# A change to a kernel

A Trainium2 kernel in Tile. Each change is traced through the code before it is run; then its result is given, and at the end why.

## The reference

~~~python
import numpy as np
import jax
import jax.numpy as jnp
def _softmax(x, axis=-1):
    return jax.nn.softmax(x, axis=axis)
def _gelu(x):
    return jax.nn.gelu(x, approximate=True)
def _silu(x):
    return jax.nn.silu(x)
def _sigmoid(x):
    return jax.nn.sigmoid(x)
def _layernorm(x, axis=-1, eps=1e-05):
    m = jnp.mean(x, axis=axis, keepdims=True)
    v = jnp.var(x, axis=axis, keepdims=True)
    return (x - m) / jnp.sqrt(v + eps)
def _scatter_add(tgt, idx, src, axis=0):
    return tgt.at[idx].add(src)
def _segment_sum(src, seg, n):
    return jax.ops.segment_sum(src, seg, n)
kernel_name = 'mk_gnn_preln_d1_gnn_r8_e6f850'
def setup_inputs(seed: int=0):
    np.random.seed(seed)
    _w = jnp.asarray
    def _rec_inputs():
        import jax
        import jax.numpy as jnp
        _gk = jax.random.key(seed)
        x = -0.000202 + 1 * jax.random.normal(jax.random.fold_in(_gk, 1), (12500, 128), jnp.float32)
        _s = jax.random.randint(jax.random.fold_in(_gk, 2), (200000,), 0, 12500, jnp.int32)
        _d = jax.random.randint(jax.random.fold_in(_gk, 3), (200000,), 0, 12500, jnp.int32)
        _loop = jnp.arange(12500, dtype=jnp.int32)
        src = jnp.concatenate([_s, _d, _loop])
        dst = jnp.concatenate([_d, _s, _loop])
        _o = jnp.argsort(dst, stable=True)
        src = src[_o]
        dst = dst[_o]
        edge_attr_20 = -8.62073e-06 + 0.999901 * jax.random.normal(jax.random.fold_in(_gk, 12), (412500, 20), jnp.float32)
        edge_weight = jax.random.uniform(jax.random.fold_in(_gk, 13), (412500,), jnp.float32, 0.0, 0.999999)
        return (x, src, dst, edge_attr_20, edge_weight)
    x, src, dst, edge_attr_20, edge_weight = _rec_inputs()
    def _L0_gnn_setup():
        import jax, jax.numpy as jnp
        import numpy as np
        N_ATOMS = 6250
        N_EDGES = 200000
        N_ATOM_BASIS = 128
        N_RBF = 20
        N_FILTERS = 128
        LOG2 = 0.6931471805599453
        def ssp(x):
            return jax.nn.softplus(x) - LOG2
        key = jax.random.key(seed)
        ks = jax.random.split(key, 16)
        x = jax.random.normal(ks[0], (N_ATOMS, N_ATOM_BASIS), dtype=jnp.float32)
        f_ij = jax.random.normal(ks[1], (N_EDGES, N_RBF), dtype=jnp.float32)
        rcut_ij = jax.random.uniform(ks[2], (N_EDGES,), dtype=jnp.float32)
        idx_i = jnp.sort(jax.random.randint(ks[3], (N_EDGES,), 0, N_ATOMS))
        idx_j = jax.random.randint(ks[4], (N_EDGES,), 0, N_ATOMS)
        s = lambda fi: 1.0 / np.sqrt(fi)
        W_in2f = jax.random.normal(ks[5], (N_ATOM_BASIS, N_FILTERS), dtype=jnp.float32) * s(N_ATOM_BASIS)
        W_f1 = jax.random.normal(ks[6], (N_RBF, N_FILTERS), dtype=jnp.float32) * s(N_RBF)
        b_f1 = jnp.zeros((N_FILTERS,), dtype=jnp.float32)
        W_f2 = jax.random.normal(ks[7], (N_FILTERS, N_FILTERS), dtype=jnp.float32) * s(N_FILTERS)
        b_f2 = jnp.zeros((N_FILTERS,), dtype=jnp.float32)
        W_o1 = jax.random.normal(ks[8], (N_FILTERS, N_ATOM_BASIS), dtype=jnp.float32) * s(N_FILTERS)
        b_o1 = jnp.zeros((N_ATOM_BASIS,), dtype=jnp.float32)
        W_o2 = jax.random.normal(ks[9], (N_ATOM_BASIS, N_ATOM_BASIS), dtype=jnp.float32) * s(N_ATOM_BASIS)
        b_o2 = jnp.zeros((N_ATOM_BASIS,), dtype=jnp.float32)
        return {'x': x, 'f_ij': f_ij, 'rcut_ij': rcut_ij, 'idx_i': idx_i, 'idx_j': idx_j, 'W_in2f': W_in2f, 'W_f1': W_f1, 'b_f1': b_f1, 'W_f2': W_f2, 'b_f2': b_f2, 'W_o1': W_o1, 'b_o1': b_o1, 'W_o2': W_o2, 'b_o2': b_o2}
    _L0_gnn_all = _L0_gnn_setup()
    _L0_gnn_in = {k: v for k, v in _L0_gnn_all.items() if k in ('W_in2f', 'W_f1', 'b_f1', 'W_f2', 'b_f2', 'W_o1', 'b_o1', 'W_o2', 'b_o2')}
    del _L0_gnn_all
    return {'x': x, 'src': src, 'dst': dst, 'edge_attr_20': edge_attr_20, 'edge_weight': edge_weight, 'L0_gnn_W_in2f': _L0_gnn_in['W_in2f'], 'L0_gnn_W_f1': _L0_gnn_in['W_f1'], 'L0_gnn_b_f1': _L0_gnn_in['b_f1'], 'L0_gnn_W_f2': _L0_gnn_in['W_f2'], 'L0_gnn_b_f2': _L0_gnn_in['b_f2'], 'L0_gnn_W_o1': _L0_gnn_in['W_o1'], 'L0_gnn_b_o1': _L0_gnn_in['b_o1'], 'L0_gnn_W_o2': _L0_gnn_in['W_o2'], 'L0_gnn_b_o2': _L0_gnn_in['b_o2']}
def reference(x, src, dst, edge_attr_20, edge_weight, L0_gnn_W_in2f, L0_gnn_W_f1, L0_gnn_b_f1, L0_gnn_W_f2, L0_gnn_b_f2, L0_gnn_W_o1, L0_gnn_b_o1, L0_gnn_W_o2, L0_gnn_b_o2):
    import jax
    import jax.numpy as jnp
    def _L0_gnn_ref(x, f_ij, rcut_ij, idx_i, idx_j, W_in2f, W_f1, b_f1, W_f2, b_f2, W_o1, b_o1, W_o2, b_o2):
        import jax, jax.numpy as jnp
        import numpy as np
        N_ATOMS = 6250
        N_EDGES = 200000
        N_ATOM_BASIS = 128
        N_RBF = 20
        N_FILTERS = 128
        LOG2 = 0.6931471805599453
        def ssp(x):
            return jax.nn.softplus(x) - LOG2
        h = x @ W_in2f
        Wij = ssp(f_ij @ W_f1 + b_f1) @ W_f2 + b_f2
        Wij = Wij * rcut_ij[:, None]
        x_ij = h[idx_j] * Wij
        agg = jax.ops.segment_sum(x_ij, idx_i, num_segments=h.shape[0])
        out = ssp(agg @ W_o1 + b_o1) @ W_o2 + b_o2
        return out
    h = jnp.maximum(_layernorm(x, axis=-1), 0.0)
    x = x + _L0_gnn_ref(h, edge_attr_20, edge_weight, src, dst, L0_gnn_W_in2f, L0_gnn_W_f1, L0_gnn_b_f1, L0_gnn_W_f2, L0_gnn_b_f2, L0_gnn_W_o1, L0_gnn_b_o1, L0_gnn_W_o2, L0_gnn_b_o2)
    return x
~~~

## The kernel

This version passes the check below. Parts that the changes do not touch are left out, as marked.

~~~python
from contextlib import ExitStack
import concourse.bass as bass
import concourse.tile as tile
from concourse import mybir
from concourse.ap import dram_disjoint_views
from concourse.masks import make_identity
from concourse._compat import with_exitstack
F32 = mybir.dt.float32
BF16 = mybir.dt.bfloat16
F16 = mybir.dt.float16
I32 = mybir.dt.int32
AF = mybir.ActivationFunctionType
ALU = mybir.AluOpType
PSUM = bass.MemoryType.PSUM
P = 128
TG = 16
CH = 512
NCHUNK = TG * P // CH
QT = CH // P
SEGS = (88, 40, 30, 14, 14, 8, 8)
XK = 300
RW = P + 1
VIEWS = 16
BG = 8
ZR = 8
ZN = 1
WR = 32
UT = 6
BIG = float(1 << 11)
EPS = 1e-5
FIRST = 64
DIRECT = 6
LONE = 3
NEAR = 2 * P
def ceil_div(a, b):
    return -(-a // b)
# ... lines 37 to 57 left out
):
    nc = tc.nc
    N, D = x.shape
    NG, _, RBF, _ = f_t.shape
    NT = NG * TG
    assert D == P and src_t.shape == (P, NT)
    NTILE = ceil_div(N, P)
    SUMT = ceil_div(N + P, P)
    parts = next(n for n in range(3, SUMT + 1) if SUMT % n == 0)
    const = ctx.enter_context(tc.tile_pool(name="const", bufs=1))
    NBLK = NTILE
    NFLAG = 6 * len(SEGS) + 11
    QB = QT * NBLK
    assert sum(SEGS) == NG
    NCH = ceil_div(n_edges, CH)
    class Segment:
        def __init__(self, k):
            self.g0 = sum(SEGS[:k])
            self.c0 = self.g0 * NCHUNK
            self.c1 = min((self.g0 + SEGS[k]) * NCHUNK, NCH)
            own = [c * CH * N // n_edges for c in (self.c0, self.c1)]
            self.b0 = max(0, own[0] - P // 2) // (P * BG) * BG
# ... lines 80 to 82 left out
            def low(m):
                return max(0, int(m - 5 * m ** 0.5)) // ZR * ZR
            self.low = low(mean)
            self.low_last = low(mean * (N % P or P) / P)
            self.rows = self.row(NBLK)
            self.table = tc.dram_tile([self.rows, RW], F32, name=f"slots{k}")
            self.views = dram_disjoint_views(self.table[:, :], VIEWS + 1)
            self.clears = []
            self.cleared = self.c0 + (self.c1 - self.c0) // 2 if k == 0 else self.c0
        def tiles(self, b):
            return self.T + (self.b0 <= b < self.b1)
        def row(self, b):
            return (b * self.T + min(max(b - self.b0, 0), self.b1 - self.b0)) * P
    def sbuf(name, shape, dtype=F32):
        return const.tile(shape, dtype, name=name)
    def spread(t, n):
        return t[:, None, :].to_broadcast([t.shape[0], n, P])
    QN = QT * P
    NQ = ceil_div(N, QN)
    NC = NG * NCHUNK
    NPART = ceil_div(NC, P)
    WP = 3 * WR
# ... lines 105 to 109 left out
    for c in range(NC):
        n = c * CH * N // n_edges
        table_of.append(0 if n < QN - NEAR - P else min(n // QN, NQ - 1) + 1)
    ident = sbuf("ident", [P, P])
    eps = sbuf("eps", [P, 1])
# ... lines 115 to 122 left out
    before = sbuf("before", [P, P])
# ... lines 124 to 127 left out
    after = sbuf("after", [P, P], F16)
# ... lines 129 to 140 left out
    ln = ctx.enter_context(tc.tile_pool(name="ln", bufs=2))
    state = ctx.enter_context(tc.tile_pool(name="state", bufs=1))
    early_room = state.tile([P, NTILE * P], F32, name="early_room", tag="agg")
# ... lines 144 to 147 left out
    rows_at = NPART * CH * 3 // 2 + CH
    assert DIRECT < NPART
    dst_near = early_room[:, CH:(DIRECT + 1) * CH].bitcast(I32).rearrange("p (k e) -> p k e", e=CH)
    heads = [slice(0, FIRST), slice(FIRST, NC)]
    shifts = [sbuf(f"shift{i}", [1, h.stop - h.start], I32) for i, h in enumerate(heads)]
    def early_row(k):
        return early_room[0:1, rows_at + k * NC:rows_at + (k + 1) * NC]
    first = early_row(0).bitcast(I32)
    base, last_w, strays, kept_in = (early_row(k) for k in range(1, 5))
    def load_x(q):
        n = min(QT, NTILE - q * QT)
        full = min(n, N // P - q * QT)
        xb = ln.tile([P, QT, P], F32, name="xb")
        i0 = int(q == 0)
        if full < n:
            nc.vector.memset(xb[:, full:n, :], 0.0)
            nc.sync.dma_start(xb[:N % P, full, :], x[q * QN + full * P:N, :])
        if full:
            nc.sync.dma_start(xb[:, i0:full, :], x[q * QN + i0 * P:q * QN + full * P, :]
                              .rearrange("(c p) f -> p c f", p=P))
        return xb
    def near_load(a, b):
        nc.sync.dma_start(dst_near[:, a:b, :],
                          dst_c[a:b, :][None, :, :].to_broadcast([P, b - a, CH]))
    def near_check():
        row = dst_near[0:1, :, :].rearrange("p k e -> p (k e)")
        over = early_row(5)[:, 1:2]
        for i, op in enumerate((ALU.max, ALU.min)):
            nc.vector.tensor_reduce(over, row, axis=mybir.AxisListType.X, op=op)
            nc.vector.tensor_scalar(bad[:, NFLAG - 4 - i:NFLAG - 3 - i], over,
                                    float(P - 1) if i == 0 else 0.0, None,
                                    op0=ALU.is_gt if i == 0 else ALU.is_lt)
            yield
    def first_load(i):
        h = heads[i]
        nc.sync.dma_start(first[:, h], dst_c[h, 0:1].rearrange("c o -> o c"))
    def bounds(i, engine):
        h = heads[i]
        c0 = h.start
        while c0 < h.stop:
            t = table_of[c0]
            c1 = next((c for c in range(c0, h.stop) if table_of[c] != t), h.stop)
            engine.memset(base[:, c0:c1], float(tables[t][0]))
            engine.memset(last_w[:, c0:c1], float(tables[t][1] - WR))
            c0 = c1
            yield
    def shift(i):
        h = heads[i]
        nc.vector.tensor_sub(strays[:, h], first[:, h], base[:, h])
        nc.vector.tensor_scalar(kept_in[:, h], strays[:, h], 0.0, None, op0=ALU.max)
        nc.vector.tensor_tensor(kept_in[:, h], kept_in[:, h], last_w[:, h], op=ALU.min)
        nc.vector.tensor_copy(shifts[i], kept_in[:, h])
        nc.vector.tensor_tensor(strays[:, h], strays[:, h], kept_in[:, h], op=ALU.not_equal)
        nc.vector.tensor_reduce(bad[:, NFLAG - 1 - i:NFLAG - i], strays[:, h],
                                axis=mybir.AxisListType.X, op=ALU.max)
    def part_load(k):
        c0, n = parts_c[k]
        nc.sync.dma_start(dc[k][:n, :], dst_c[c0:c0 + n, :])
    def relative(k):
        n = parts_c[k][1]
        d0 = ln.tile([P, 1], F32, name="d0")
        nc.vector.tensor_copy(d0[:n, :], dc[k][:n, 0:1])
        nc.vector.tensor_scalar(rel[:n, k, :], dc[k][:n, :], d0[:n, :], None, op0=ALU.subtract)
    def rel_store(k):
        c0, n = parts_c[k]
        nc.sync.dma_start(rel_d[c0:c0 + n, :], rel[:n, k, :])
    def ranges(psum):
        ends = ln.tile([P, 2, NPART], F32, name="ends", bufs=1)
# ... lines 216 to 224 left out
        worst = ln.tile([P, 1], F32, name="worst_rel", bufs=1)
        nc.vector.tensor_reduce(worst, ends, axis=mybir.AxisListType.XY, op=ALU.max)
        nbad = psum.tile([P, QT, P], F32, name="nbad", tag="acc")[:1, 0, :1]
        nc.tensor.matmul(nbad, worst, ones, start=True, stop=True)
        nc.vector.tensor_copy(bad[:, NFLAG - 3:NFLAG - 2], nbad)
    def constants():
# ... lines 231 to 251 left out
        part_load(0)
        near_load(3, DIRECT)
        make_identity(nc, ident)
        for _ in bounds(0, nc.gpsimd):
# ... lines 256 to 277 left out
        for t in range(QT):
            nc.vector.memset(turn[:, :, t:t + 1], -1.0 if t % 2 else 1.0)
        nc.vector.tensor_scalar(prow_i, prow_i, 7, None, op0=ALU.logical_shift_right)
        nc.vector.tensor_copy(prow, prow_i)
        nc.vector.scalar_tensor_tensor(after, ident, BIG, after, op0=ALU.mult, op1=ALU.add)
        nc.vector.tensor_scalar(rest_of, after, -1.0, 1.0, op0=ALU.mult, op1=ALU.add)
    def biases(psum):
        nc.vector.tensor_scalar(nbf1, bf1, -1.0, None, op0=ALU.mult)
        b12 = psum.tile([P, QT, P], F32, name="b12", tag="v", bufs=3)[:, 0, :]
        nc.tensor.matmul(b12, bf1.to_broadcast([P, P]), wf2, start=True, stop=True)
        nc.vector.tensor_add(bf12, b12, bf2)
    def late_loads():
        nc.sync.dma_start(wo1, w_o1)
        nc.sync.dma_start(wo2, w_o2)
        nc.sync.dma_start(bo1, b_o1[:, None])
        nc.sync.dma_start(bo2, b_o2[None, :].to_broadcast([P, P]))
    def late_biases(psum):
        nc.vector.tensor_scalar(nbo1, bo1, -1.0, None, op0=ALU.mult)
        b12 = psum.tile([P, QT, P], F32, name="b12_out", tag="acc")[:, 0, :]
        nc.tensor.matmul(b12, bo1.to_broadcast([P, P]), wo2, start=True, stop=True)
        nc.vector.tensor_add(bo2, b12, bo2)
    early = {}
    quads = []
    def make_h(q, psum, first=False):
        n = min(QT, NTILE - q * QT)
        i0 = int(q == 0)
        if first:
            i0, n = 0, 1
        xb = x_first if first else early.pop(q, None)
        if xb is None:
            xb = load_x(q)
            for _ in range(3):
                yield
        st = ln.tile([P, QT, 6], F32, name="st")
        mv = ln.tile([P, QT, 2], F32, name="mv")
# ... lines 313 to 315 left out
        rs = ln.tile([P, QT], F32, name="rs")
# ... lines 317 to 319 left out
        ve = ln.tile([P, QT], F32, name="ve")
        nc.vector.tensor_scalar(ve[:, i0:n], mv[:, i0:n, 1], EPS, -0.5, op0=ALU.add, op1=ALU.mult)
        r2 = ln.tile([P, QT], F32, name="r2")
# ... lines 323 to 330 left out
        xps = psum.tile([P, QT, P], F32, name="xps", tag="acc")
        for i in range(i0, n):
            nc.tensor.transpose(xps[:, i, :], xb[:, i, :], ident)
        xT = ln.tile([P, QT, P], F32, name="xT")
        nc.scalar.activation(xT[:, i0:n, :], xps[:, i0:n, :], AF.Relu)
        yield
        hps = psum.tile([P, QT, P], F32, name="hps", tag="acc")
        for i in range(i0, n):
            nc.tensor.matmul(hps[:, i, :], xT[:, i, :], win, start=True, stop=True)
        hb = hb_first if first else ln.tile([P, QT, 3, P], BF16, name="hb")
        nc.scalar.activation(hb[:, i0:n, 0, :], hps[:, i0:n, :], AF.Copy)
        yield
        left = ln.tile([P, QT, P], F32, name="left")
# ... lines 344 to 346 left out
        nc.vector.tensor_sub(hb[:, i0:n, 2, :], left[:, i0:n, :], hb[:, i0:n, 1, :])
        for (b, rows), table in zip(tables, h3_t):
            lo = max(i0, max(0, b - q * QN) // P)
            hi = min(n, (b + rows - q * QN) // P)
            if lo < hi:
                r = q * QN + lo * P - b
                nc.sync.dma_start(
                    table[r:r + (hi - lo) * P, :].rearrange("(c p) f -> p c f", p=P),
                    hb[:, lo:hi, :, :].rearrange("p c k f -> p c (k f)"))
                if b + rows == QN and not first:
                    kept["first"] = True
                    yield
            if q == NQ - 1:
                for r in range(NTILE * P - b, rows, P):
                    if r >= 0:
                        nc.sync.dma_start(table[r:r + P, :], none)
# ... lines 363 to 366 left out
    def softplus_parts(a, r, z, bias):
        nc.scalar.activation(a, z, AF.Abs, bias=bias)
        nc.scalar.activation(r, z, AF.Relu, bias=bias)
    def softplus_end(a, r):
        softplus_logs(a)
        nc.vector.tensor_add(r, r, a)
    def softplus_logs(a):
        nc.scalar.activation(a, a, AF.Exp, scale=-1.0)
        nc.scalar.activation(a, a, AF.Ln, bias=half, scale=0.5)
    def x_pieces(t0, n):
        n0 = t0 * P
        full = min(n, N // P - t0)
        rest = N - n0 - full * P if full < n else 0
        pieces = []
        if full:
            pieces.append((P, slice(0, full), slice(n0, n0 + full * P)))
        if rest:
            pieces.append((rest, slice(full, n), slice(n0 + full * P, N)))
        return pieces
    def x_load(xo, pieces):
        for p, cs, rows in pieces:
            nc.sync.dma_start(xo[:p, cs, :], x[rows, :].rearrange("(c p) f -> p c f", p=p))
    def x_bias(xo, pieces):
        for p, cs, rows in pieces:
            xi = xo[:p, cs, :]
            nc.vector.tensor_add(xi, xi, spread(bo2[:p, :], xi.shape[1]))
    def finish(t0, n, sT, quad, psum, z, xo=None, bank=("v", 3)):
        pieces = x_pieces(t0, n)
        if xo is None:
            xo = quad.tile([P, QT, P], F32, name="xo", bufs=6)
# ... lines 397 to 400 left out
        a_n = quad.tile([P, 2, CH], F32, name="a_out", tag="a", bufs=2)[:, 0, :n * P]
        r_n = quad.tile([P, 2, CH], F32, name="r_out", tag="r", bufs=3)[:, 0, :n * P]
# ... lines 403 to 407 left out
        v = psum.tile([P, QT, P], F32, name="v_out", tag=bank[0], bufs=bank[1])
        for i in range(n):
            nc.tensor.matmul(v[:, i, :], r_n[:, i * P:(i + 1) * P], wo2, start=True, stop=True)
        yield
        for p, cs, rows in pieces:
            xi = xo[:p, cs, :]
            nc.vector.tensor_add(xi, xi, v[:p, cs, :])
        yield
        for p, cs, rows in pieces:
            nc.sync.dma_start(out[rows, :].rearrange("(c p) f -> p c f", p=p), xo[:p, cs, :])
    def anyway(edge, quad, psum):
        none = edge.tile([P, SUMT // parts * P], F32, name="none", bufs=1)
        nc.vector.memset(none, 0.0)
        rows = sums[:, :].rearrange("(p a c) f -> a p (c f)", p=P, a=parts)
        for a in range(parts):
            nc.sync.dma_start(rows[a], none)
        with tc.For_i(0, NG, 1) as g:
            f = edge.tile([P, CH], F32, name="f")
# ... lines 426 to 429 left out
            for name, t in (("src", src_t), ("dst", dst_t)):
                e = edge.tile([P, TG], I32, name=name)
                nc.sync.dma_start(e, t[:, bass.ds(g * TG, TG)])
                ends.append(e)
            rcut = edge.tile([P, TG], F32, name="rcut")
            nc.sync.dma_start(rcut, rcut_t[:, bass.ds(g * TG, TG)])
            src = edge.tile([P, TG], F32, name="src_f")
            nc.vector.tensor_copy(src, ends[0])
            a = edge.tile([P, NCHUNK, CH], F32, name="a")
            r = edge.tile([P, NCHUNK, CH], F32, name="r")
            for c in range(NCHUNK):
                z = psum.tile([P, 2, CH], F32, name="z")[:, 0, :]
# ... lines 442 to 445 left out
            count = edge.tile([P, TG], F32, name="count")
            other = edge.tile([P, TG], F32, name="other")
            row = edge.tile([P, TG], I32, name="row")
            for t in range(TG):
                c, i = divmod(t, QT)
                nodes = psum.tile([P, P], F32, name="nodes")
                nc.tensor.transpose(nodes, src[:, t:t + 1].to_broadcast([P, P]), ident)
                same = quad.tile([P, P], F32, name="same")
                nc.vector.tensor_scalar(same, nodes, src[:, t:t + 1], rcut[:, t:t + 1],
                                        op0=ALU.is_equal, op1=ALU.mult)
                mark = quad.tile([P, P], F32, name="mark")
# ... lines 457 to 465 left out
                near = quad.tile([P, 3, P], BF16, name="near")
# ... lines 467 to 469 left out
                v = psum.tile([P, P], F32, name="v", bufs=3)
                nc.tensor.matmul(v, r[:, c, i * P:(i + 1) * P], wf2, start=True, stop=True)
                hg = quad.tile([P, P], F32, name="hg")
                nc.vector.tensor_add(hg, near[:, 1, :], near[:, 2, :])
                nc.vector.tensor_add(hg, hg, near[:, 0, :])
                m = quad.tile([P, P], F32, name="m")
                nc.vector.tensor_add(m, v, bf2)
                nc.vector.tensor_mul(m, m, hg)
                acc = psum.tile([P, P], F32, name="acc")
                nc.tensor.matmul(acc, same, m, start=True, stop=True)
                o = quad.tile([P, P], F32, name="o")
# ... lines 481 to 484 left out
        for t0 in range(0, NTILE, QT):
            n = min(QT, NTILE - t0)
            o = quad.tile([P, QT, P], F32, name="s_out")
            nc.sync.dma_start(o[:, :n, :], sums[t0 * P:(t0 + n) * P, :].rearrange("(c p) f -> p c f", p=P))
            tps = psum.tile([P, QT, P], F32, name="t_out", tag="nodes")
            for i in range(n):
                nc.tensor.transpose(tps[:, i, :], o[:, i, :], ident)
            sT = quad.tile([P, QT, P], F32, name="sT")
            nc.scalar.activation(sT[:, :n, :], tps[:, :n, :], AF.Copy)
            z = psum.tile([P, 2, CH], F32, name="z_out", tag="z")[:, 0, :]
            for _ in finish(t0, n, sT[:, :n, :].rearrange("p c f -> p (c f)"), quad, psum, z):
                pass
    with tc.tile_pool(name="edge", bufs=2) as edge, tc.tile_pool(
        name="quad", bufs=3
    ) as quad, tc.tile_pool(name="psum", bufs=1, space=PSUM) as psum, tc.tile_pool(name="state_ps", bufs=1, space=PSUM) as state_ps:
        NB = 2
        SB = 8
        kept = {}
        free = state_ps.tile([P, CH], F32, name="free")[:, :QB]
        free_v = free.rearrange("p (t b) -> p t b", b=NBLK)
        count_ps = state_ps.tile([P, P], F32, name="count_ps")
        def clear(seg):
            todo = []
            def put(b, e, low):
                half = seg.tiles(b) * P // 2
                v = seg.views[VIEWS][seg.row(b):seg.row(e), :].rearrange(
                    "(r c) f -> r (c f)", c=half)
                for q in range(0, 2 * (e - b), P):
                    n = min(P, 2 * (e - b) - q)
                    for r in range(low, half - low, ZN * ZR):
                        w = min(ZN * ZR, half - low - r)
                        todo.append((
                            v[q:q + n, r * RW:(r + w) * RW].rearrange("r (k f) -> r k f", f=ZR * RW),
                            zero[:n, None, :].to_broadcast([n, w // ZR, ZR * RW])))
# ... lines 519 to 522 left out
            for b in range(full, NBLK):
                low = seg.low if b < NBLK - 1 else seg.low_last
                half = seg.tiles(b) * P // 2
                n = (half - 2 * low) // ZR
# ... lines 527 to 531 left out
        class Group:
            def __init__(self, g):
                self.g = g
                self.seg = next(s for s in segs if s.g0 * NCHUNK <= g * NCHUNK < s.c1)
                self.n = min(NCHUNK, NCH - g * NCHUNK)
                if g % NB == 0:
                    kept["f"] = edge.tile([P, NB, CH], F32, name="f")
                    for j in range(NCHUNK if g else 0):
                        self.load_f(j)
                self.f = kept["f"][:, g % NB, :]
                i = g - self.seg.g0
                if i % SB == 0:
                    w = min(SB, ceil_div(self.seg.c1, NCHUNK) - g) * TG
                    cols = slice(g * TG, g * TG + w)
                    src_i = edge.tile([P, SB * TG], I32, name="src_i")
                    rcut = edge.tile([P, SB * TG], F32, name="rcut")
# ... lines 548 to 556 left out
                if (g + 1) * NCHUNK > DIRECT:
                    self.rel = edge.tile([WP, NCHUNK, CH], BF16, name="rel", bufs=4)
# ... lines 559 to 563 left out
            def load_f(self, j):
                g = self.g
                nc.sync.dma_start(kept["f"][32 * j:32 * j + RBF, :, :],
                                  f_t[g:g + NB, j].rearrange("b k n -> k b n"))
            def rows(self, c):
                k = self.g * NCHUNK + c
                if k < DIRECT:
                    return
                assert "first" in kept
# ... lines 573 to 575 left out
                self.near[c] = edge.tile([WP, P], BF16, name="near", bufs=8)
# ... lines 577 to 580 left out
            def columns(self):
                if len(self.cols) == 3:
                    w, src_i, _ = self.cols
                    part = edge.tile([P, SB * TG], I32, name="part")
                    nc.vector.tensor_scalar(part[:, :w], src_i[:, :w], 7, None,
                                            op0=ALU.logical_shift_right)
                    blk = edge.tile([P, SB * TG], F32, name="blk")
                    nc.vector.tensor_copy(blk[:, :w], part[:, :w])
                    nc.vector.tensor_scalar(src_i[:, :w], src_i[:, :w], P - 1, None,
                                            op0=ALU.bitwise_and)
                    place = edge.tile([P, SB * TG], F32, name="place")
# ... lines 592 to 595 left out
                    row = edge.tile([P, 2, SB * TG], F32, name="row_of")
# ... lines 597 to 605 left out
                    start = edge.tile([P, SB * TG], F32, name="start")
# ... lines 607 to 617 left out
            def hidden(self, c):
                z = psum.tile([P, 2, CH], F32, name="z")
                for k in range(2):
                    rows = slice(32 * (c + k), 32 * (c + k) + RBF)
                    nc.tensor.matmul(z[:, k, :], wf1[rows, :], self.f[rows, :],
                                     start=True, stop=True)
                self.pair[c] = z
            def hidden_half(self, k):
                if k % 2 == 0:
                    self.z = psum.tile([P, 2, CH], F32, name="z")
                rows = slice(32 * k, 32 * k + RBF)
                nc.tensor.matmul(self.z[:, k % 2, :], wf1[rows, :], self.f[rows, :],
                                 start=True, stop=True)
            def hidden_log(self, c):
                z = self.pair[c]
                a = quad.tile([P, 2, CH], F32, name="a", bufs=2)
                self.pair[c] = z, a
                self.logs(z, a)
            def logs(self, z, a):
                nc.scalar.activation(a, z, AF.Abs, bias=bf1)
                nc.scalar.activation(a, a, AF.Exp, scale=-1.0)
                nc.scalar.activation(a, a, AF.Ln, bias=half, scale=0.5)
            def hidden_end(self, c):
                z, a = self.pair[c]
                r = quad.tile([P, 2, CH], F32, name="r")
                nc.vector.scalar_tensor_tensor(r, z, nbf1, a, op0=ALU.max, op1=ALU.add)
                self.pair[c] = r
            def halves(self, c):
                z = self.z
                a = quad.tile([P, 2, CH], F32, name="a", bufs=2)
                r = quad.tile([P, 2, CH], F32, name="r")
                self.pair[c] = r
                for k in range(2):
                    self.logs(z[:, k, :], a[:, k, :])
                    yield
                    nc.vector.scalar_tensor_tensor(r[:, k, :], z[:, k, :], nbf1, a[:, k, :],
                                                   op0=ALU.max, op1=ALU.add)
                    yield
            def blocks(self, c):
                inb = quad.tile([P, QT, NBLK], F16, name="inb")
                nc.vector.tensor_tensor(
                    inb, count_ps[:, None, :NBLK].to_broadcast([P, QT, NBLK]),
                    self.blk[:, c * QT:(c + 1) * QT, None].to_broadcast([P, QT, NBLK]),
                    op=ALU.is_equal)
                self.inb[c] = inb.rearrange("p t b -> p (t b)")
            def rank(self, c):
                seg = self.seg
                if c == 0:
                    self.top = edge.tile([P, TG], F32, name="top")
                    self.slot = edge.tile([P, TG], I32, name="slot", bufs=4)
# ... lines 668 to 677 left out
            def rank_end(self, c):
# ... lines 679 to 694 left out
                if c == self.n - 1 or self.g < LONE:
                    w = slice(c * QT if self.g < LONE else 0, (c + 1) * QT)
                    top = self.top[:, w]
                    nc.vector.scalar_tensor_tensor(top, top, -BIG,
                                                   turn.rearrange("p c t -> p (c t)")[:, w],
                                                   op0=ALU.add, op1=ALU.mult)
                    nc.vector.tensor_add(top, top, self.start[:, w])
                    nc.vector.tensor_scalar(self.slot[:, w], top, 0.0, float(seg.rows - 1),
                                            op0=ALU.max, op1=ALU.min)
            def pass_on(self):
                nc.tensor.matmul(free, rest_of, kept["inb"], start=False, stop=False,
                                 skip_group_check=True)
            def used(self):
                used = state.tile([1, QT, NBLK], F32, name="used")
                nc.vector.tensor_copy(used.rearrange("p t b -> p (t b)"), free[0:1, :])
                return used
            def limit(self, k, op, bound, used):
                ext = state.tile([1, 1], F32, name="ext")
                nc.vector.tensor_reduce(ext, used, axis=mybir.AxisListType.XY,
                                        op=ALU.max if op == ALU.is_gt else ALU.min)
                nc.vector.tensor_scalar(bad[:, k:k + 1], ext, float(bound), None, op0=op)
            def window(self, c):
                k = self.g * NCHUNK + c
                at = quad.tile([P, CH], BF16, name="at")
                if k < DIRECT:
                    nc.vector.tensor_scalar(at, dst_near[:, k, :], node, None, op0=ALU.is_equal)
                else:
                    at = at[:WP, :]
                    nc.vector.tensor_scalar(at, self.rel[:, c, :], prow[:WP, :], None,
                                            op0=ALU.is_equal)
                self.at_w = at
            def bias(self, c):
                v = psum.tile([P, QT, P], F32, name="v", bufs=3)
                if self.g * NCHUNK + c < 1:
                    nc.tensor.matmul(v.rearrange("p t f -> p (t f)"),
                                     ones[0:1, :].to_broadcast([1, P]), spread(bf12[0:1, :], QT),
                                     start=True, stop=False, skip_group_check=True)
                else:
                    nc.scalar.activation(v, spread(bf12, QT), AF.Copy)
                return v
            def value(self, c, v):
                r = self.pair[c // 2 * 2][:, c % 2, :]
                for i in range(QT):
                    nc.tensor.matmul(v[:, i, :], r[:, i * P:(i + 1) * P], wf2,
                                     start=False, stop=True, skip_group_check=True)
                return v
            def pick(self, c, at, ps):
                if self.g * NCHUNK + c < DIRECT:
                    parts = [hb_first[:, 0, j, :] for j in range(3)]
                else:
                    parts = [self.near.pop(c)]
                for i in range(QT):
                    for j, rows in enumerate(parts):
                        nc.tensor.matmul(ps[:, i, :], at[:, i * P:(i + 1) * P], rows,
                                         start=i == 0 and j == 0,
                                         stop=i == QT - 1 and j == len(parts) - 1,
                                         skip_group_check=True)
            def picked(self, c, ps):
                hg = quad.tile([P, QT, P], F32, name="hg", bufs=2)
                for i in range(QT):
                    j = c * QT + i
                    nc.scalar.activation(hg[:, i, :], ps[:, i, :], AF.Copy,
                                         scale=self.rcut[:, j:j + 1])
                return hg
            def message(self, c, v, hg):
                if c % 2 == 0:
                    kept["o"] = quad.tile([P, 2 * QT, RW], F32, name="o", bufs=4)
# ... lines 762 to 766 left out
                for i in range(QT):
# ... lines 768 to 774 left out
                    if i == 0 and self.g * NCHUNK + c == self.seg.cleared:
                        for name in self.seg.clears:
                            tc.add_manual_dep(
# ... lines 778 to 781 left out
        class Collect:
            def __init__(self, seg):
                self.seg = seg
                self.units = []
                b = 0
                while b < NBLK:
                    T = seg.tiles(b)
                    n = next(n for n in (4, 2, 1) if n == 1 or n * T <= UT and b % n == 0
                             and b + n <= NBLK and seg.tiles(b + n - 1) == T)
                    k = ceil_div(T, UT)
                    cuts = [T * i // k for i in range(k + 1)]
                    self.units += [(b, n, t0, t1 - t0) for t0, t1 in zip(cuts, cuts[1:])]
                    b += n
                self.m, self.to, self.acc, self.done = {}, {}, {}, []
                self.banks = [("acc", 1)]
            def load(self, u):
                if u >= len(self.units):
                    return
                b, nb, t0, nt = self.units[u]
                T, r = self.seg.tiles(b), self.seg.row(b)
                m = edge.tile([P, UT, RW], F32, name="m", bufs=6)
                nc.sync.dma_start(
                    m[:, :nb * nt, :].rearrange("p (b t) f -> p b (t f)", b=nb),
                    self.seg.table[r:r + nb * T * P, :]
                    .rearrange("(b p t) f -> p b t f", p=P, t=T)[:, :, t0:t0 + nt, :]
                    .rearrange("p b t f -> p b (t f)"))
                self.m[u] = m
            def compare(self, u):
                _, nb, _, nt = self.units[u]
                n = nb * nt
                to = edge.tile([P, UT, P], F32, name="to", bufs=3)
                nc.vector.tensor_tensor(to[:, :n, :], count_ps[:, None, :].to_broadcast([P, n, P]),
                                        self.m[u][:, :n, P:].to_broadcast([P, n, P]),
                                        op=ALU.is_equal)
                self.to[u] = to
            def add(self, u):
                b0, nb, t0, nt = self.units[u]
                m, to = self.m.pop(u), self.to.pop(u)
                for j in range(nb * nt):
                    b, t = b0 + j // nt, t0 + j % nt
                    i = b % QT
                    if i == 0 and t == 0:
                        tag, bufs = self.banks[b // QT % len(self.banks)]
                        self.acc[b // QT] = psum.tile([P, QT, P], F32, name="acc", tag=tag,
                                                      bufs=bufs)
                    nc.tensor.matmul(self.acc[b // QT][:, i, :], m[:, j, :P], to[:, j, :],
                                     start=t == 0, stop=t == self.seg.tiles(b) - 1)
                    if t == self.seg.tiles(b) - 1 and (i == QT - 1 or b == NBLK - 1):
                        self.done.append(b)
                        owed.append(self)
            def ends(self, u):
                b0, nb, t0, nt = self.units[u]
                b = b0 + nb - 1
                return t0 + nt == self.seg.tiles(b) and (b % QT == QT - 1 or b == NBLK - 1)
            def keep(self):
                for b in self.done:
                    b0 = b // QT * QT
                    acc = self.acc.pop(b // QT)
                    if "agg" not in kept:
                        kept["agg"] = state.tile([P, NBLK, P], F32, name="agg")
                    sums_b = kept["agg"][:, b0:b + 1, :]
                    if self.seg is segs[0]:
                        nc.scalar.activation(sums_b, acc[:, :b + 1 - b0, :], AF.Copy)
                    else:
                        nc.vector.tensor_add(sums_b, sums_b, acc[:, :b + 1 - b0, :])
                self.done = []
        groups = {}
        NEXT = table_of.index(1) - 1
        LG, LW, LR, LZ = 12, 6, 6, 4
        def of(k):
            return groups[k // NCHUNK], k % NCHUNK
        hgs, ats, vs, bs = {}, {}, {}, {}
        summed = []
        owed = []
        made = {}
        def part(name, upto, make):
            for j in range(made.get(name, -1) + 1, min(upto, NCH - 1) + 1):
                make(*of(j))
                made[name] = j
        def pairs(make):
            return lambda g, c: None if c % 2 else make(g, c)
        def rows(g, c):
            g.rows(c)
        def blocks(g, c):
            if c == 0:
                for _ in g.columns():
                    pass
            g.blocks(c)
        def hidden(g, c):
            g.hidden(c)
        def hidden_log(g, c):
            g.hidden_log(c)
        def hidden_end(g, c):
            g.hidden_end(c)
        def window(g, c):
            g.window(c)
            ats[g.g * NCHUNK + c] = g.at_w
        def group(j):
            if j not in groups and j < NG:
                groups[j] = Group(j)
        def ranks(j):
            if 0 <= j < NCH:
                g, c = of(j)
                g.rank(c)
                yield
                g.rank_end(c)
        tops, ps = [], {}
        def picks(k):
            g, c = of(k)
            ps[k] = psum.tile([P, QT, P], F32, name="picked", tag="v", bufs=3)
            g.pick(c, ats.pop(k), ps[k])
        def step(k, units=()):
            def has(j):
                return 0 <= j < NCH
            group((k + LG) // NCHUNK)
            part("rows", min(k + LW, NEXT if k < NEXT - 2 else NCH) if k > 2 else DIRECT - 1, rows)
            for c, u in units:
                c.load(u + AHEAD)
            if k in vs:
                g, c = of(k)
                g.message(c, vs.pop(k), hgs.pop(k))
            if k == 3:
                part("end", 4, pairs(hidden_end))
            for r in tops:
                for _ in r:
                    pass
            tops.clear()
            for c in owed:
                c.keep()
            owed.clear()
            if has(k + 1):
                g, c = of(k + 1)
                hgs[k + 1] = g.picked(c, ps.pop(k + 1))
                vs[k + 1] = g.value(c, bs.pop(k + 1))
            if has(k + 2):
                picks(k + 2)
                g, c = of(k + 2)
                bs[k + 2] = g.bias(c)
            part("window", k + 3, window)
            part("end", min(k + LZ - 2, made.get("log", -1)), pairs(hidden_end))
            part("blocks", min(k + LR + 1, k + 2 + max(0, k - 3) // 2), blocks)
            for c, u in units:
                c.compare(u)
            upto = max(made["rank"], min(k + LR, k + 2 + max(0, k - 3) // 2))
            ready = [ranks(j) for j in range(made["rank"] + 1, upto + 1)]
            made["rank"] = upto
            for r in ready[:-1]:
                for _ in r:
                    pass
            for r in ready[-1:]:
                next(r, None)
                tops.append(r)
            part("log", min(k + LZ - 1, made["hidden"]), pairs(hidden_log))
            part("hidden", k + LZ, pairs(hidden))
            for c, u in units:
                if summed:
                    summed[0].add(summed[1])
                summed[:] = c, u
        zeros = {}
        units = {}
        collects = [Collect(seg) for seg in segs]
        AHEAD = 3
        clears = [(seg, d) for seg in segs for d in clear(seg)]
        due = [seg.cleared - 20 if seg is segs[0] else seg.c0 - 10 for seg in segs]
        todo = [sum(seg is s for s, _ in clears) for seg in segs]
        t0, i = 0, 0
        while i < len(segs):
            j = max(range(i, len(segs)), key=lambda j: sum(todo[i:j + 1]) / (due[j] - t0))
            n = sum(todo[i:j + 1])
            for m in range(n):
                zeros.setdefault(t0 + m * (due[j] - t0) // n, []).append(clears.pop(0))
            t0, i = due[j], j + 1
        at = [seg.c1 + 9 for seg in segs[:-1]]
        work = [sum(seg.tiles(b) for b in range(NBLK)) for seg in segs[:-1]]
        end = NCH + 6
        rate = {}
        while len(rate) < len(at):
            n = len(at) - len(rate)
            j = max(range(n), key=lambda j: sum(work[j:n]) / (end - at[j]))
            for i in range(j, n):
                rate[i] = sum(work[j:n]) / (end - at[j])
            end = at[j]
        pos = 0.0
        todo = []
        for i, c in enumerate(collects[:-1]):
            for u, (_, nb, _, nt) in enumerate(c.units):
                pos = max(pos, at[i])
                todo.append((int(pos), c, u))
                pos += nb * nt / rate[i]
        i, k = 0, todo[0][0]
        units[k] = [todo[0][1:]]
        while i < len(todo):
            k += 1
            while i < len(todo) and todo[i][0] < k:
                if i + 1 < len(todo):
                    units.setdefault(k, []).append(todo[i + 1][1:])
                else:
                    units.setdefault(k, [])
                i += 1
                if todo[i - 1][1].ends(todo[i - 1][2]):
                    break
        def x_ahead(homes):
            pending = []
            for q, xo in homes:
                n = min(QT, NTILE - q * QT)
                pieces = x_pieces(q * QT, n)
                x_load(xo, pieces)
                xs[q] = xo
                pending.append((xo, pieces))
                yield
                yield
                if len(pending) > 2:
                    x_bias(*pending.pop(0))
            for w in pending:
                yield
                x_bias(*w)
        def as_quad(t):
            return t.rearrange("p (c f) -> p c f", f=P)
        xs = {}
        NX = 14
        def early_homes():
            for q in range(NX):
                if q < 6:
                    yield q, quad.tile([P, QT, P], F32, name="xo", bufs=6)
                elif q < 12:
                    yield q, ln.tile([P, QT, P], F32, name="xo", tag=("xb", "xT", "left")[q // 2 - 3],
                                     bufs=2)
                else:
                    t = ln.tile([P, QT, 3, P], BF16, name="xo", tag="hb", bufs=2)
                    yield q, as_quad(t.rearrange("p c k f -> p (c k f)")[:, :2 * CH].bitcast(F32))
        def late_homes():
            t = None
            for q in range(NX, NQ):
                i = (q - NX) % 2
                if i == 0:
                    if q < NX + 8:
                        t = edge.tile([P, NCHUNK, CH], BF16, name="xr", tag="rel", bufs=4)
                        t = t.rearrange("p c e -> p (c e)").bitcast(F32)
                    else:
                        t = edge.tile([P, NB, CH], F32, name="xf", tag="f")
                        t = t.rearrange("p b e -> p (b e)")
                yield q, as_quad(t[:, i * CH:(i + 1) * CH])
        def rest():
            first_load(1)
            yield from near_check()
            part_load(1)
            late_loads()
            yield from bounds(1, nc.vector)
            shift(1)
            for k in range(1, NPART):
                relative(k)
                if k + 1 < NPART:
                    part_load(k + 1)
                yield
                yield
                rel_store(k)
                for _ in range(4):
                    yield
            yield from ranges(psum)
            late_biases(psum)
        def side():
            others = rest()
            for i in range(1000):
                if i % 9 == 0 and 2 + i // 9 < NQ:
                    quads.append(make_h(2 + i // 9, psum))
                for m in list(quads):
                    if next(m, 1):
                        quads.remove(m)
                if i >= 5 and next(others, 1) and not quads and 2 + i // 9 >= NQ:
                    return
                yield
        with tc.manual_schedule():
            constants()
            nc.scalar.activation(count_ps, places, AF.Copy)
            lone, h0, h1 = make_h(0, psum, True), make_h(0, psum), make_h(1, psum)
            g = groups[0]
            next(lone)
            next(lone)
            biases(psum)
            next(lone)
            part("window", 0, window)
            columns = g.columns()
            next(columns)
            next(lone)
            g.hidden_half(0)
            halves = g.halves(0)
            bs[0] = g.bias(0)
            next(lone)
            g.blocks(0)
            next(halves)
            ready = ranks(0)
            next(ready)
            next(lone)
            picks(0)
            hgs[0] = g.picked(0, ps.pop(0))
            next(halves)
            for _ in columns:
                pass
            next(ready, None)
            vs[0] = g.value(0, bs.pop(0))
            g.hidden_half(1)
            g.message(0, vs.pop(0), hgs.pop(0))
            part("window", 1, window)
            picks(1)
            bs[1] = g.bias(1)
            next(halves)
            g.blocks(1)
            ready = ranks(1)
            next(ready)
            next(halves)
            hgs[1] = g.picked(1, ps.pop(1))
            next(ready, None)
            vs[1] = g.value(1, bs.pop(1))
            g.hidden_half(2)
            part("window", 2, window)
            picks(2)
            g.hidden_half(3)
            halves = g.halves(2)
            next(halves)
            bs[2] = g.bias(2)
            relative(0)
            rel_store(0)
            early[1] = load_x(1)
            group(1)
            group(2)
            g.message(1, vs.pop(1), hgs.pop(1))
            g.blocks(2)
            ready = ranks(2)
            next(ready)
            next(halves)
            hgs[2] = g.picked(2, ps.pop(2))
            next(halves)
            vs[2] = g.value(2, bs.pop(2))
            next(ready, None)
            part("window", 3, window)
            picks(3)
            bs[3] = g.bias(3)
            next(halves)
            made.update(rank=2, blocks=2, hidden=3, end=3, log=3, rows=DIRECT - 1)
            part("hidden", 4, pairs(hidden))
            part("window", 4, window)
            g.message(2, vs.pop(2), hgs.pop(2))
            for _ in range(4):
                next(h0)
            aside = side()
            x_early, x_late = x_ahead(early_homes()), x_ahead(late_homes())
            assert all(k > 1 for k in units)
            for k in range(2, max(NCH, max(units) + 1)):
                for seg, d in sum((zeros.get(j, []) for j in range(0 if k == 2 else k, k + 1)), []):
                    seg.clears.append(nc.sync.dma_start(*d).ins.name)
                now = units.get(k, ())
                for c, u in now:
                    if u == 0:
                        for i in range(AHEAD):
                            c.load(i)
                step(k, now)
                if k == 2:
                    shift(0)
                for _ in range(2):
                    next(h0, None)
                for _ in range((0, 0, 1, 1, 2, 2)[k] if k < 6 else 1):
                    next(h1, None)
                if k > NEXT - 3:
                    next(aside, None)
                if k >= XK:
                    next(x_early, None)
                if k >= NCH - 2:
                    next(x_late, None)
            summed[0].add(summed[1])
            for c in owed:
                c.keep()
            owed.clear()
            worst = state.tile([1, 1], F32, name="worst")
            nc.vector.tensor_reduce(worst, bad, axis=mybir.AxisListType.X, op=ALU.max)
            nc.vector.tensor_copy(flag, worst)
            for _ in x_early:
                pass
            for _ in x_late:
                pass
            last = collects[-1]
            last.banks = [("acc", 1), ("v", 3)]
            z = psum.tile([P, 2, CH], F32, name="z_out", tag="z")
            outs = []
            for q in range(NQ):
                n = min(QT, NTILE - q * QT)
                sT = kept["agg"][:, q * QT:q * QT + n, :].rearrange("p c f -> p (c f)")
                outs.append(finish(q * QT, n, sT, quad, psum, z[:, q % 2, :], xs[q]))
            def stages(q):
                for d in (1, 2, 3, 4, 5):
                    if 0 <= q - d < NQ:
                        next(outs[q - d], None)
            for u in range(5):
                last.load(u)
            last.compare(0)
            last.compare(1)
            q = 0
            for u in range(len(last.units)):
                last.load(u + 5)
                if u + 2 < len(last.units):
                    last.compare(u + 2)
                done = last.done
                last.done = []
                last.add(u)
                if done:
                    now, last.done = last.done, done
                    last.keep()
                    last.done = now
                    stages(q)
                    q += 1
            last.keep()
            owed.clear()
            for q in range(q, NQ + 5):
                stages(q)
    missed = nc.values_load(flag[0:1, 0:1], min_val=0, max_val=P)
    with tc.If(missed > 0):
        with tc.tile_pool(name="any_e", bufs=2) as edge, tc.tile_pool(
            name="any_q", bufs=2
        ) as quad, tc.tile_pool(name="any_ps", bufs=1, space=PSUM) as psum:
            anyway(edge, quad, psum)
_WEIGHTS = ["W_in2f", "W_f1", "b_f1", "W_f2", "b_f2", "W_o1", "b_o1", "W_o2", "b_o2"]
def kernel(**inputs):
    import numpy as np
    import concourse.bacc as bacc
    from concourse.bass_utils import run_bass_kernel_spmd
    x = np.ascontiguousarray(inputs["x"])
    edge_attr = np.asarray(inputs["edge_attr_20"])
    n_edges, n_rbf = edge_attr.shape
    size = TG * P
    pad = -n_edges % size
    def padded(a, spread=0):
        more = np.arange(pad, dtype=a.dtype) * spread % x.shape[0]
        return np.concatenate([np.asarray(a), more.astype(a.dtype)])
    def by_partition(a):
        return np.ascontiguousarray(a.reshape(-1, P).T)
    dst = np.pad(np.asarray(inputs["dst"]), (0, pad), mode="edge")
    f_t = np.pad(edge_attr, ((0, pad), (0, 0)))
    f_t = f_t.reshape(-1, NCHUNK, CH, n_rbf).transpose(0, 1, 3, 2)
    arrays = {
        "x": x,
        "src_t": by_partition(padded(inputs["src"], P)),
        "dst_t": by_partition(dst),
        "dst_c": dst.reshape(-1, CH),
        "rcut_t": by_partition(padded(inputs["edge_weight"])),
        "f_t": np.ascontiguousarray(f_t),
    }
    for name in _WEIGHTS:
        arrays[name] = np.ascontiguousarray(inputs[f"L0_gnn_{name}"])
    nc = bacc.Bacc("TRN2", target_bir_lowering=False, num_devices=1)
    args = [
        nc.dram_tensor(f"in_{k}", a.shape, mybir.dt.from_np(a.dtype), kind="ExternalInput").ap()
        for k, a in arrays.items()
    ]
    args.append(nc.dram_tensor("out_0", x.shape, F32, kind="ExternalOutput").ap())
    with tile.TileContext(nc) as tc:
        gnn_kernel(tc, *args, n_edges)
    r = run_bass_kernel_spmd(nc, [{f"in_{k}": a for k, a in arrays.items()}], core_ids=[0])
    return r.results[0]["out_0"]
~~~

## The check

Each version is built for the chip and then run in the instruction-level simulator with its race detector on. The run must end, and the outputs must be finite and agree with the reference within bounds. A version can fail by a data race, a semaphore race, a deadlock, NaN or inf, wrong values, a read of memory that it has not written, or a refusal by the build. The simulator fills memory that was never written with NaN and refuses most reads of bytes that still belong to an earlier tile. Tile gives a tile its slot at its first write; tiles of one tag take their slots in the order in which the code first writes them, while other ready work may be reordered; a deadlock over slots is found when the kernel is built. The race detector takes semaphore waits and drains, with what follows from them, as order. Queue order serves between TensorE's matmuls and transposes, except in the row-tile case below; on another engine it does not order a compute instruction's write after an earlier compute instruction's read, whatever the distance. It also counts as data races, when nothing orders them, two engines on one PSUM bank and 32-partition quadrant, reads included; two matmuls from different row tiles of one tiling mode into one bank and quadrant; and two Pool instructions in which different Q7 cores both read or both write the same 16 partitions, the cores being counted from each operand's start partition. A wait on an engine's compute instruction covers its earlier compute instructions. Most reads of SBUF or PSUM bytes last written under another tensor's name are refused, padding included.

## Change 1, to the kernel above

~~~diff
--- before.py
+++ after.py
@@ -894,7 +894,7 @@
             def has(j):
                 return 0 <= j < NCH
             group((k + LG) // NCHUNK)
-            part("rows", min(k + LW, NEXT if k < NEXT - 2 else NCH) if k > 2 else DIRECT - 1, rows)
+            part("rows", min(k + LW, NEXT if k < NEXT - 1 else NCH) if k > 3 else DIRECT - 1, rows)
             for c, u in units:
                 c.load(u + AHEAD)
             if k in vs:
@@ -1135,12 +1135,14 @@
                         for i in range(AHEAD):
                             c.load(i)
                 step(k, now)
-                if k == 2:
+                if k == 3:
                     shift(0)
-                for _ in range(2):
+                    next(h0)
+                    next(h0)
+                for _ in range((0, 0, 0, 1, 1, 2, 2)[k] if k < 7 else 1):
+                    next(h1, None)
+                if k == 7:
                     next(h0, None)
-                for _ in range((0, 0, 1, 1, 2, 2)[k] if k < 6 else 1):
-                    next(h1, None)
                 if k > NEXT - 3:
                     next(aside, None)
                 if k >= XK:
~~~

### Trace

1. Hunk one: `part("rows", ...)` opens to NEXT..NCH from k = NEXT-1 rather than NEXT-2, and leaves DIRECT-1 at k > 3 rather than k > 2. It touches `near` tiles (tag near, bufs 8) and the `h3_t` DRAM tables. Hunk two: `shift(0)` moves from k = 2 to k = 3 (`shifts[0]`, `strays`, `kept_in`, `bad`). h0 gets two bare nexts at k = 3 and one at k = 7, in place of two per trip. h1 gets 0,1,1,2,2 for k = 2..6, in place of 1,1,2,2 for k = 2..5.

2. First consumers of rows. At step 3, upto is 5, which `made.update(... rows=DIRECT - 1)` already holds, so nothing is issued. At step 4, min(10, NEXT) applies. NEXT: `n = c * CH * N // n_edges` is about 15.5c, and `QN - NEAR - P` = 128, so c = 9 is the first with table 1 and NEXT = 8. Step 4 issues rows 6, 7, 8. `picks(k + 2)` in step 4 pops near(6) later in that same step. Step 3's `window(6)` reads `self.rel`, not near; rel is allocated in the partly unseen `__init__`. This order closes on `part("rows")` standing before `picks(k + 2)` in `step`.

3. Does `assert "first" in kept` hold at step 4? Some make_h lines are left out, so yields are counted from use. `lone` takes six bare nexts before `picks(0)` reads `hb_first`, so it yields at least six times. It never takes the yield under `and not first`. The earlier code gave h0 four nexts, then two after step 2, and needed `kept["first"]` at step 3, so the flag falls by h0's sixth next. The new code reaches the sixth next after step 3, before step 4. The assertion holds, and the bare nexts do not run out, since h0 has at least lone's yields.

4. `shift(0)` at k = 3 writes `shifts[0]` before step 4's rows. It reads `first` and `base`, filled earlier. Rows 6 to 8 come after it; this place is in order.

5. h1 count: old 1+1+2+2 = 6 by the end of k = 5, ahead of table 1 reads at step 6. New 1+1+2+2 = 6 by the end of k = 6; rows at step 7 go to min(13, NCH). The shift by one trip matches for h1. It does not enter the flag's yield, because its q*QN + hi lies outside a table ending at 512.

6. Does h0 finish its stores by step 7? The loop `for (b, rows), table in zip(tables, h3_t)` stores a table, then, where `b + rows == QN and not first`, sets the flag and yields. Table 0 serves nodes below 128; table 1 serves n // QN = 0, and its windows must reach past 512, since it waits on h1. So the table that ends at QN is table 0, the first in the zip. At that yield quad 0's blocks 1..3 are in table 0 only. Table 1's `nc.sync.dma_start` waits for the following next.

7. Which next holds that yield? It is at most the sixth. With five yields ahead of the loop, lone's sixth next passes `hb[:, i0:n, 2, :]` right before `picks(0)`, and h0's sixth stops at the flag. Left-out lines could place it at the fifth, but the placement of lone's last next favours the sixth. In the old loop the seventh came after step 3, well before step 6. Now the seventh is `if k == 7: next(h0, None)`, standing after `step(k, now)`.

8. Trip k = 7 by hand: step(7) runs rows(9)..rows(13), each loading a window from table 1. Chunk 9 starts near node 139, in block 1 of quad 0. Lone stored block 0 only (`i0, n = 0, 1`); h0 owns blocks 1..3 through i0 = 1. Their write into table 1 is traced after these reads, so under `tc.manual_schedule()` and program-order dependencies the loads see bytes nobody has written. Tile can order the later store after the reads, which removes a race but not the missing data.

9. Consequence: near(9) is read by picks(9) in the same step, and the one-hot product with NaN rows would spread. The read itself comes first. Slots: quad 2 starts through aside at k = 6 and its `hb` is written many nexts later, after h0's seventh; no cycle shows there.

10. Weighing: counts for h1, the flag and shift agree; the seventh next of h0 comes after the first table 1 loads. Forecast: a read of never-written table rows, with NaN as its later form; the remaining doubt is the unseen yields.

Verdict before the run: it reads memory that it has not written, or goes out of bounds (chance of passing: 17 in 100).

### Result

The version produced NaN or inf.

~~~text
NonfiniteError: h3_1_92 has 12288 nan elements, 100%
~~~

## Trying a fix

Step 8 found this: rows(9) to rows(13) at step 7 precede h0's seventh next. In the message, `h3_1` fits table 1; 12288 elements are `WR` = 32 rows of 3 × 128, one whole window, hence 100% NaN. Table 1's store must come before step 7.

~~~diff
--- before.py
+++ after.py
@@ -1142,5 +1142,5 @@
                 for _ in range((0, 0, 0, 1, 1, 2, 2)[k] if k < 7 else 1):
                     next(h1, None)
-                if k == 7:
+                if k > 3:
                     next(h0, None)
                 if k > NEXT - 3:
~~~

h0 now advances once after each of steps 4, 5 and 6, so its seventh next, likely the one storing quad 0 into table 1, is traced before step 7's window loads, with two nexts to spare. The delayed `shift(0)`, the later rows and the h1 count stay. h0's sixth next still comes before h1 first takes an `acc` tile. The remaining risk is an unseen yield in `make_h` or a race hidden so far. Chance of passing: 86 in 100.

The patched version passed the check.

The run confirms that the windows lacked an h0 store traced before step 7; it was in the simulator only, not on a chip. The patch cures the order and keeps the delayed rows and `shift(0)`. It gives up the single next at k = 7: h0 now advances once per trip from k = 4. That the seventh next does the storing remains a guess at left-out lines, and the change's other parts were not tested alone.

## Why change 1 failed

A read depends only on writes traced before it; a later store cannot supply it. Tile takes its dependencies from the order in which the code issues the accesses. The original kernel was protected by `for _ in range(2):`, with which h0's seventh next fell after step 3.

A chip (not run) would be harmed too: the windows would hold whatever the table's memory held.

The trace in hindsight. The forecast was right as to the cause; the checker reported it as NaN in the table operand, where step 10 ranked the unwritten read first and NaN as "its later form". Steps 7 and 8 decided it, and they hold.

Recounted: lone takes six nexts before `picks(0)`; in the failing version h0 gets 4 + 2 = 6 before step 7; h1 has six before the first loads beyond row 8 in both schedules.

Steps 3, 6 and 7 rested on left-out lines of `make_h` and of the tables: the place of the flag's yield and the extent of the second table were inferred. The patched version gives h0 its seventh, eighth and ninth nexts before step 7. Its pass shows that the missing store comes by the ninth at the latest; it fits the seventh but does not single it out.

To carry over. When a change re-times `next` calls on a generator that stores a table, count which next issues the store and check that it is traced before the first step that loads from that table.
